# A change to a kernel

A Trainium2 kernel in raw Bass for eight cores. Each change is traced through the code before it is run; then its result is given, and at the end why.

## The reference

~~~python
import numpy as np
import jax
import jax.numpy as jnp
def _softmax(x, axis=-1):
    return jax.nn.softmax(x, axis=axis)
def _gelu(x):
    return jax.nn.gelu(x, approximate=True)
def _silu(x):
    return jax.nn.silu(x)
def _sigmoid(x):
    return jax.nn.sigmoid(x)
def _layernorm(x, axis=-1, eps=1e-5):
    m = jnp.mean(x, axis=axis, keepdims=True)
    v = jnp.var(x, axis=axis, keepdims=True)
    return (x - m) / jnp.sqrt(v + eps)
def _scatter_add(tgt, idx, src, axis=0):
    return tgt.at[idx].add(src)
def _segment_sum(src, seg, n):
    return jax.ops.segment_sum(src, seg, n)
kernel_name = 'mk_seq_postln_d1_jaxref_1024_3ed59e'
def setup_inputs(seed: int = 0):
    np.random.seed(seed)
    _w = jnp.asarray
    def _L0_attn_setup():
        import jax, jax.numpy as jnp
        import numpy as np
        import math
        D_MODEL = 1024
        N_HEADS = 16
        HEAD_DIM = D_MODEL // N_HEADS
        ROT_DIM = min(32, D_MODEL // 4)
        def _xavier(key, fan_in, fan_out):
            lim = math.sqrt(6.0 / (fan_in + fan_out))
            return jax.random.uniform(key, (fan_in, fan_out), jnp.float32, -lim, lim)
        key = jax.random.key(seed)
        ks = jax.random.split(key, 6)
        x = jax.random.normal(ks[0], (2, 2048, D_MODEL), jnp.float32)
        Wq = _xavier(ks[1], D_MODEL, D_MODEL)
        Wk = _xavier(ks[2], D_MODEL, D_MODEL)
        Wv = _xavier(ks[3], D_MODEL, D_MODEL)
        Wr = _xavier(ks[4], D_MODEL, N_HEADS * ROT_DIM)
        Wo = _xavier(ks[5], D_MODEL, D_MODEL)
        z = jnp.zeros((D_MODEL,), jnp.float32)
        zr = jnp.zeros((N_HEADS * ROT_DIM,), jnp.float32)
        return {'x': x, 'Wq': Wq, 'bq': z, 'Wk': Wk, 'bk': z, 'Wv': Wv, 'bv': z, 'Wr': Wr, 'br': zr, 'Wo': Wo, 'bo': z}
    _L0_attn_in = _L0_attn_setup()
    def _L0_ffn_setup():
        import jax, jax.numpy as jnp
        import numpy as np
        B, S, D, O, E, K = (4, 2048, 1024, 1024, 8, 2)
        key = jax.random.key(seed)
        ks = jax.random.split(key, 5)
        scale_in = 1.0 / np.sqrt(D)
        x = jax.random.normal(ks[0], (B, S, D), dtype=jnp.float32)
        gate_w = jax.random.uniform(ks[1], (E, D), jnp.float32, -scale_in, scale_in)
        gate_b = jax.random.uniform(ks[2], (E,), jnp.float32, -scale_in, scale_in)
        expert_w = jax.random.uniform(ks[3], (E, D, O), jnp.float32, -scale_in, scale_in)
        expert_b = jax.random.uniform(ks[4], (E, O), jnp.float32, -scale_in, scale_in)
        return {'x': x, 'gate_w': gate_w, 'gate_b': gate_b, 'expert_w': expert_w, 'expert_b': expert_b}
    _L0_ffn_in = _L0_ffn_setup()
    _d = {
        "L0_attn_x": _L0_attn_in["x"],
        "L0_attn_Wq": _L0_attn_in["Wq"],
        "L0_attn_bq": _L0_attn_in["bq"],
        "L0_attn_Wk": _L0_attn_in["Wk"],
        "L0_attn_bk": _L0_attn_in["bk"],
        "L0_attn_Wv": _L0_attn_in["Wv"],
        "L0_attn_bv": _L0_attn_in["bv"],
        "L0_attn_Wr": _L0_attn_in["Wr"],
        "L0_attn_br": _L0_attn_in["br"],
        "L0_attn_Wo": _L0_attn_in["Wo"],
        "L0_attn_bo": _L0_attn_in["bo"],
        "L0_ffn_gate_w": _L0_ffn_in["gate_w"],
        "L0_ffn_gate_b": _L0_ffn_in["gate_b"],
        "L0_ffn_expert_w": _L0_ffn_in["expert_w"],
        "L0_ffn_expert_b": _L0_ffn_in["expert_b"],
    }
    _x0 = _d["L0_attn_x"]
    _d["L0_attn_x"] = jax.random.normal(jax.random.fold_in(jax.random.key(seed), 1), (4, 4096, 1024), dtype=_x0.dtype)
    del _x0
    return _d
def reference(L0_attn_x, L0_attn_Wq, L0_attn_bq, L0_attn_Wk, L0_attn_bk, L0_attn_Wv, L0_attn_bv, L0_attn_Wr, L0_attn_br, L0_attn_Wo, L0_attn_bo, L0_ffn_gate_w, L0_ffn_gate_b, L0_ffn_expert_w, L0_ffn_expert_b):
    def _L0_attn_ref(x, Wq, bq, Wk, bk, Wv, bv, Wr, br, Wo, bo):
        import jax, jax.numpy as jnp
        import numpy as np
        import math
        D_MODEL = 1024
        N_HEADS = 16
        HEAD_DIM = D_MODEL // N_HEADS
        ROT_DIM = min(32, D_MODEL // 4)
        def _xavier(key, fan_in, fan_out):
            lim = math.sqrt(6.0 / (fan_in + fan_out))
            return jax.random.uniform(key, (fan_in, fan_out), jnp.float32, -lim, lim)
        B, S, _ = x.shape
        H, Dh, Dr = (N_HEADS, HEAD_DIM, ROT_DIM)
        q = (x @ Wq + bq).reshape(B, S, H, Dh)
        k = (x @ Wk + bk).reshape(B, S, H, Dh)
        v = (x @ Wv + bv).reshape(B, S, H, Dh)
        r = (x @ Wr + br).reshape(B, S, H, Dr)
        q = jnp.concatenate([q, r], axis=-1)
        k = jnp.concatenate([k, r], axis=-1)
        scale = 1.0 / math.sqrt(Dh + Dr)
        scores = jnp.einsum('bqhd,bkhd->bhqk', q * scale, k)
        attn = jax.nn.softmax(scores, axis=-1)
        out = jnp.einsum('bhqk,bkhd->bqhd', attn, v).reshape(B, S, H * Dh)
        return out @ Wo + bo
    def _L0_ffn_ref(x, gate_w, gate_b, expert_w, expert_b):
        import jax, jax.numpy as jnp
        import numpy as np
        B, S, D, O, E, K = (4, 2048, 1024, 1024, 8, 2)
        logits = jnp.einsum('bsd,ed->bse', x, gate_w) + gate_b
        if K < E:
            topv, topi = jax.lax.top_k(logits, K)
            keep = jax.nn.one_hot(topi, E, dtype=jnp.float32).sum(axis=-2)
            logits = jnp.where(keep > 0, logits, -jnp.inf)
        gate_score = jax.nn.softmax(logits, axis=-1)
        expert_out = jnp.einsum('bsd,edo->bseo', x, expert_w) + expert_b
        out = jnp.einsum('bseo,bse->bso', expert_out, gate_score)
        return out
    x = L0_attn_x
    x = _layernorm(x + _L0_attn_ref(x, L0_attn_Wq, L0_attn_bq, L0_attn_Wk, L0_attn_bk, L0_attn_Wv, L0_attn_bv, L0_attn_Wr, L0_attn_br, L0_attn_Wo, L0_attn_bo), axis=-1)
    x = _layernorm(x + _L0_ffn_ref(x, L0_ffn_gate_w, L0_ffn_gate_b, L0_ffn_expert_w, L0_ffn_expert_b), axis=-1)
    return x
~~~

## The kernel

This version passes the check below. Parts that the changes do not touch are left out, as marked.

~~~python
import math
import numpy as np
from contextlib import ExitStack
import concourse.bass as bass
import concourse.mybir as mybir
from concourse.bass_utils import run_bass_kernel_spmd
F32 = mybir.dt.float32
BF16 = mybir.dt.bfloat16
U32 = mybir.dt.uint32
AF = mybir.ActivationFunctionType
ALU = mybir.AluOpType
AX = mybir.AxisListType
B, S, D = 4, 4096, 1024
H, DH, DR = 16, 64, 32
DC = DH + DR
SCALE = 1.0 / math.sqrt(DC)
E = 8
SQ = S // 2
NKV = S // 512
NQ = SQ // 512
NKC = S // 128
NTC = SQ // 128
# ... lines 23 to 29 stand in the diff
                          ("wqkvr", [28, 128, D]), ("wo", [D, D]), ("gw_fm", [128, 64]), ("gb", [E]),
                          ("ew", [E, D, D]), ("eb", [E, D]),
                          ("b_fm", [128, 28]), ("bo", [D]),
                          ("ident", [128, 128]), ("cst", [128, NCST])):
        t[name] = nc.dram_tensor(name, shape, F32, kind="ExternalInput")
    t["out"] = nc.dram_tensor("out", [SQ, D], F32, kind="ExternalOutput")
    t["ks"] = nc.dram_tensor("ks", [D, 2 * S], BF16)
    t["rs"] = nc.dram_tensor("rs", [H * DR, 2 * S], BF16)
    t["qs"] = nc.dram_tensor("qs", [D, 2 * SQ], BF16)
    t["nk"] = nc.dram_tensor("nk", [H, 2 * S], BF16)
    t["nq"] = nc.dram_tensor("nq", [H, 2 * SQ], BF16)
# ... lines 41 to 47 stand in the diff
        self.nc, self.st = nc, st
    def sb(self, name, shape, dt=F32):
        return self.st.enter_context(self.nc.sbuf_tensor(name, shape, dt))
    def ps(self, name, shape):
        return self.st.enter_context(self.nc.psum_tensor(name, shape, F32))
    def sem(self, name):
        return self.st.enter_context(self.nc.semaphore(name))
def consts(nc, g):
    m = Mem(nc, g)
    return {"id": m.sb("id_sb", [128, 128]), "idb": m.sb("idb", [128, 128], BF16),
            "onesb": m.sb("onesb", [128, 128], BF16), "b_fm": m.sb("b_fm_sb", [128, 28]),
            "c1024": m.sb("c1024", [128, 1]), "ceps": m.sb("ceps", [128, 1]),
            "czero": m.sb("czero", [128, 1]), "cn30": m.sb("cn30", [128, 1])}
def phase1(nc, t, c, ao, kqv0, s_vst, s_head0):
# ... lines 62 to 65 left out
    with ExitStack() as st:
# ... lines 67 to 98 left out
        s_w = [m.sem("s_w0"), m.sem("s_w1")]
# ... lines 100 to 423 left out
def phase2(nc, t, c, ao, kqv0, s_wo, s_vst, s_head0):
# ... lines 425 to 429 left out
    with ExitStack() as st:
# ... lines 431 to 446 left out
        with nc.Block() as blk:
# ... lines 448 to 533 left out
            def _(e):
                def normalise(bi):
# ... lines 536 to 541 left out
                    t3 = tot[:, :].rearrange("p (q d) -> p q d", q=8, d=DH)
                    e.tensor_add(t3, o3[:, :, 0:DH], o3[:, :, DH + 1:VW]).then_inc(s2nr, 1)
# ... lines 544 to 546 left out
                    e.tensor_mul(dst[:, :, hh * DH:hh * DH + DH], t3, r3).then_inc(s2no, 1)
                for it in range(0, NIT, 2):
# ... lines 549 to 557 left out
                                     p_h[n % NP][:, :]).then_inc(s2p, 1)
                    if it % NKC == LAG and it > NKC:
# ... lines 560 to 574 stand in the diff
        wf = wring[:, 10240:24576].bitcast(F32)
        xq = [wf[:, i * D:(i + 1) * D] for i in range(2)]
# ... lines 577 to 587 stand in the diff
        gb_b = m.sb("gb_b", [128, 8])
        st3 = [m.sb(f"st3{i}", [128, 8]) for i in range(2)]
        lg = m.sb("lg", [128, 128])
        r1 = m.sb("r1", [128, 128])
        r2 = m.sb("r2", [128, 128])
        oh1 = m.sb("oh1", [128, 128])
        oh2 = m.sb("oh2", [128, 128])
        mb = m.sb("mb", [128, 128], BF16)
# ... lines 596 to 603 stand in the diff
        rowf = m.sb("rowf", [128, 32])
# ... lines 605 to 616 stand in the diff
        def inner(x, n, k):
# ... lines 618 to 627 stand in the diff
        s_xb, s_ta, s_ah, s_al, s_y, s_s1 = (m.sem("s_xb"), m.sem("s_ta"), m.sem("s_ah"), m.sem("s_al"),
                                             m.sem("s_y"), m.sem("s_s1"))
# ... lines 630 to 632 left out
        s_hp, s_lp, s_hth, s_htl, s_lgm, s_lg = (m.sem("s_hp"), m.sem("s_lp"), m.sem("s_hth"),
                                                 m.sem("s_htl"), m.sem("s_lgm"), m.sem("s_lg"))
# ... lines 635 to 648 stand in the diff
            m.sem("s_co"))
        s_cd = [m.sem(f"s_cd{i}") for i in range(8)]
# ... lines 651 to 657 stand in the diff
                e.dma_start(cst[:, :], t["cst"][:, :]).then_inc(s_cst, 16)
# ... lines 659 to 666 stand in the diff
                    e.dma_start(xq[tc % 2], t["x_q"][tc * 128:(tc + 1) * 128, :]).then_inc(s_xq[tc % 2], 16)
                    if tc >= 1:
                        e.wait_ge(s_lo, tc)
                        e.dma_start(t["h1s"][(tc - 1) * 128:tc * 128, :],
                                    xrow[(tc - 1) % 2][:, :]).then_inc(s_hd[(tc - 1) % 2], 16)
# ... lines 672 to 677 stand in the diff
                for i in range(8):
# ... lines 679 to 718 stand in the diff
                        e.wait_ge(s_cb, 2 * (tc - 7))
                    for (k, dst) in ((0, y1), (1, y2)):
                        e.indirect_dma_start(dst[tc % 8], None, t["ysc"][:, :],
                                             bass.IndirectOffsetOnAxis(
                                                 ap=slot_i[:, 2 * tc + k:2 * tc + k + 1], axis=0)
                                             ).then_inc(s_yg[tc % 8], 16)
            @blk.tensor
            def _(e):
# ... lines 727 to 738 left out
                def split_product(out, lhs_h, lhs_l, rhs_h, rhs_l):
                    for j in range(8):
                        e.matmul(out, lhs_h(j), rhs_h(j), start=(j == 0), stop=False)
                        e.matmul(out, lhs_h(j), rhs_l(j), start=False, stop=False)
                        mm = e.matmul(out, lhs_l(j), rhs_h(j), start=False, stop=(j == 7))
                    return mm
                def project(tc):
                    for ot in range(2):
# ... lines 747 to 753 left out
                        split_product(bk[2 + slot % 3][:, :],
                                      lambda j: a[:, j * 128:j * 128 + 128],
                                      lambda j: a[:, D + j * 128:D + j * 128 + 128],
                                      lambda j: wo(ot, 0, j), lambda j: wo(ot, 1, j)).then_inc(s_y, 1)
                def h1_transposes(tc):
                    e.wait_ge(s_lo, tc + 1)
                    for (hl, sem, done) in ((0, s_hp, s_hth), (1, s_lp, s_htl)):
# ... lines 761 to 768 left out
                def logits(tc):
# ... lines 770 to 773 left out
                    else:
                        e.wait_ge(s_gwl, 1)
# ... lines 776 to 801 left out
                e.wait_ge(s_tri, 1)
                e.wait_ge(s_lg, NTC)
                e.matmul(bk[7][:, 0:128], triu[:, :], mb[:, :], start=True, stop=False, skip_group_check=True)
                for tc in range(NTC):
                    mm = e.matmul(t3(bk[7][:, (tc + 1) * 8:136], NTC - tc), c["onesb"][:, :],
                                  outer(mb[:, tc * 8:tc * 8 + 8], NTC - tc, 8), start=False,
                                  stop=(tc == NTC - 1), skip_group_check=True)
                mm.then_inc(s_rk, 1)
                for k in range(32):
                    if k % 16 == 0:
                        e.wait_ge(s_ab, 4 * (k // 16 + 1))
# ... lines 813 to 868 stand in the diff
                    for half in range(2):
                        e.wait_ge(s_ta, 2 * tc + half + 1)
                        if tc >= 2:
                            e.wait_ge(s_y, 2 * (tc - 1))
                        e.copy(aT[tc % 2][:, half * 512:half * 512 + 512], bk[half][:, :]).then_inc(s_ah, 1)
                def h1_hi(tc):
# ... lines 875 to 878 left out
                    e.copy(xrow[tc % 2][:, 0:D], ao[:, tc * D:(tc + 1) * D]).then_inc(s_hi, 1)
                def h1T_hi(tc):
# ... lines 881 to 883 left out
                    e.copy(hT[tc % 2][:, 0:D], bk[5][:, :].bitcast(BF16)).then_inc(s_hth, 1)
                e.wait_ge(s_cst, 48)
                e.copy(gw_h[:, :], gw_f[:, :]).then_inc(s_gwh, 1)
                attn_hi(0)
                for tc in range(NTC):
# ... lines 889 to 895 left out
                    e.activation(sq3, s1b[tc % 2], AF.Square, accum_out=st3[tc % 2][:, 2:3]).then_inc(s_sq, 1)
                    e.wait_ge(s_rc, tc + 1)
                    e.activation(st3[tc % 2][:, 7:8], st3[tc % 2][:, 6:7], AF.Sqrt).then_inc(s_sd, 1)
                    h1_hi(tc)
# ... lines 900 to 938 stand in the diff
            @blk.vector
            def _(e):
# ... lines 941 to 946 left out
                def h1T_lo(tc):
# ... lines 948 to 950 left out
                    e.tensor_copy(hT[tc % 2][:, D:2 * D], bk[6][:, :].bitcast(BF16)).then_inc(s_htl, 1)
                def logits_out(tc):
                    e.wait_ge(s_lgm, tc + 1)
                    e.tensor_add(lg[:, tc * 8:tc * 8 + 8], bk[7][:, 0:8], gb_b[:, :]).then_inc(s_lg, 1)
                def stats(sv, s_step, n):
                    e.tensor_scalar(sv[:, 3:4], sv[:, 0:1], sv[:, 1:2], c["c1024"][:, :], op0=ALU.add,
                                    op1=ALU.mult).then_inc(s_step, 1)
# ... lines 958 to 966 left out
                e.wait_ge(s_gwh, 1)
                e.tensor_sub(gw_l[:, :], gw_f[:, :], gw_h[:, :]).then_inc(s_gwl, 1)
# ... lines 969 to 972 left out
                e.tensor_add(bo_b[:, 512:1024], bo_b[:, 512:1024], bk[3][:, :]).then_inc(s_bw, 1)
                for tc in range(NTC):
# ... lines 975 to 994 left out
                    e.tensor_scalar(ao[:, tc * D:(tc + 1) * D], s1b[tc % 2], sv[:, 3:4], sv[:, 7:8],
                                    op0=ALU.subtract, op1=ALU.mult).then_inc(s_h1, 1)
                    e.wait_ge(s_h1, tc + 1)
                    e.wait_ge(s_hi, tc + 1)
                    e.tensor_sub(xrow[tc % 2][:, D:2 * D], ao[:, tc * D:(tc + 1) * D],
                                 xrow[tc % 2][:, 0:D]).then_inc(s_lo, 1)
# ... lines 1001 to 1004 left out
                e.wait_ge(s_lg, NTC)
                e.wait_ge(s_cst, 48)
                e.tensor_reduce(m1, t3(lg[:, :]), AX.X, ALU.max).then_inc(s_rt, 1)
                e.wait_ge(s_rt, 1)
                e.tensor_tensor(t3(r1[:, :]), t3(lg[:, :]), inner(m1, 16, 8), ALU.is_equal).then_inc(s_rt, 1)
                e.wait_ge(s_rt, 2)
                e.tensor_tensor(t3(r2[:, :]), t3(r1[:, :]), outer(W8, 16, 8), ALU.mult).then_inc(s_rt, 1)
                e.wait_ge(s_rt, 3)
                e.tensor_reduce(c1, t3(r2[:, :]), AX.X, ALU.max).then_inc(s_rt, 1)
                e.wait_ge(s_rt, 4)
                e.tensor_tensor(t3(oh1[:, :]), t3(r2[:, :]), inner(c1, 16, 8), ALU.is_equal).then_inc(s_rt, 1)
                e.wait_ge(s_rt, 5)
                e.scalar_tensor_tensor(r1[:, :], oh1[:, :], c["cn30"][:, :], lg[:, :], op0=ALU.mult,
                                       op1=ALU.add).then_inc(s_rt, 1)
                e.wait_ge(s_rt, 6)
                e.tensor_reduce(m2, t3(r1[:, :]), AX.X, ALU.max).then_inc(s_rt, 1)
                e.wait_ge(s_rt, 7)
                e.tensor_tensor(t3(r2[:, :]), t3(r1[:, :]), inner(m2, 16, 8), ALU.is_equal).then_inc(s_rt, 1)
                e.wait_ge(s_rt, 8)
                e.tensor_tensor(t3(r1[:, :]), t3(r2[:, :]), outer(W8, 16, 8), ALU.mult).then_inc(s_rt, 1)
                e.wait_ge(s_rt, 9)
                e.tensor_reduce(c1, t3(r1[:, :]), AX.X, ALU.max).then_inc(s_rt, 1)
                e.wait_ge(s_rt, 10)
                e.tensor_tensor(t3(oh2[:, :]), t3(r1[:, :]), inner(c1, 16, 8), ALU.is_equal).then_inc(s_rt, 1)
                e.wait_ge(s_rt, 11)
                e.tensor_add(mb[:, :], oh1[:, :], oh2[:, :]).then_inc(s_mb, 1)
                e.tensor_sub(dm, m2, m1).then_inc(s_gd, 1)
                e.wait_ge(s_rk, 1)
# ... lines 1033 to 1074 stand in the diff
                    e.tensor_tensor(amat[:, k, :], outer(IO, 16, 128), inner(rowf[:, k], 16, 128),
                                    ALU.is_equal).then_inc(s_ab, 1)
                    e.tensor_tensor(b[:, :, 0:NCOL], outer(IO[:, 0:NCOL], 16, NCOL), inner(colf[:, k], 16, NCOL),
                                    ALU.is_equal).then_inc(s_ab, 1)
                    e.wait_ge(s_ab, 4 * h + 2)
                    e.tensor_scalar(b[:, :, NCOL:2 * NCOL], b[:, :, 0:NCOL], PI, None,
                                    op0=ALU.mult).then_inc(s_ab, 1)
                    e.wait_ge(s_ab, 4 * h + 3)
                    e.tensor_tensor(b[:, :, 0:NCOL], b[:, :, 0:NCOL], inner(TCV[:, k], 16, NCOL),
                                    ALU.mult).then_inc(s_ab, 1)
# ... lines 1085 to 1137 stand in the diff
                    e.scalar_tensor_tensor(y1[p], y1[p], g1[:, tc:tc + 1], ao[:, tc * D:(tc + 1) * D],
                                           op0=ALU.mult, op1=ALU.add).then_inc(s_ca, 1)
                    e.wait_ge(s_ca, tc + 1)
                    for ot in range(2):
                        o = slice(ot * 512, ot * 512 + 512)
# ... lines 1143 to 1149 stand in the diff
                    if tc + 1 < NTC:
                        combine(tc + 1)
# ... lines 1152 to 1155 left out
                    e.tensor_scalar(y1[p], y1[p], sv[:, 3:4], sv[:, 7:8], op0=ALU.subtract,
                                    op1=ALU.mult).then_inc(s_co, 1)
def build():
    nc = bass.Bass("TRN2", target_bir_lowering=False)
    t = declare(nc)
    with ExitStack() as g:
        c = consts(nc, g)
        with ExitStack() as p:
            m = Mem(nc, p)
            ao = m.sb("ao", [128, NTC * D])
            kqv0 = m.sb("kqv0", [128, KQV], BF16)
            s_vst, s_head0, s_wo = m.sem("s_vst"), m.sem("s_head0"), m.sem("s_wo")
            phase1(nc, t, c, ao, kqv0, s_vst, s_head0)
            phase2(nc, t, c, ao, kqv0, s_wo, s_vst, s_head0)
            phase34(nc, t, c, ao, kqv0, s_wo)
# ... lines 1171 to 1182 stand in the diff
          for (k, v) in inputs.items() if k != "L0_attn_x"}
    ident = np.eye(128, dtype=np.float32)
    b_fm = np.ascontiguousarray(np.concatenate(
        [ws["L0_attn_" + n].reshape(-1, 128).T for n in ("bk", "bq", "bv", "br")], axis=1))
    gw_fm = np.ascontiguousarray(ws["L0_ffn_gate_w"].reshape(E, 8, 128).transpose(2, 1, 0).reshape(128, 64))
    cst = constants()
# ... lines 1189 to 1191 left out
    for core in range(8):
        b, half = core // 2, core % 2
        own = xs[b, half * SQ:(half + 1) * SQ]
# ... lines 1195 to 1210 left out
~~~

## The check

Each version is built for the chip and then run in the instruction-level simulator with its race detector on. The run must end, and the outputs must be finite and agree with the reference within bounds. A version can fail by a data race, a semaphore race, a deadlock, NaN or inf, wrong values, a read of memory that it has not written, or a refusal by the build. The simulator fills memory that was never written with NaN and refuses most reads of bytes that still belong to an earlier tile.

## Change 1, to the kernel above

~~~diff
--- before.py
+++ after.py
@@ -23,7 +23,8 @@
 VW = 2 * DH + 1
 VL = NKC * VW
 KQV = 2 * S + 2 * SQ + VL
-NCST = 257
+NCST = 330
+NT = 39
 def declare(nc):
     t = {}
     for (name, shape) in (("xt", [NKV, 128, 8 * 512]), ("x_q", [SQ, D]),
@@ -41,7 +42,7 @@
     t["vscr"] = nc.dram_tensor("vscr", [128, H, VL], BF16)
     t["wsp"] = [nc.dram_tensor(f"wsp{i}", [(E + 1) * 128, 8 * D], BF16) for i in range(2)]
     t["h1s"] = nc.dram_tensor("h1s", [SQ, 2 * D], BF16)
-    t["ysc"] = nc.dram_tensor("ysc", [46 * 128, D], F32)
+    t["ysc"] = nc.dram_tensor("ysc", [NT * 128, D], F32)
     return t
 class Mem:
     def __init__(self, nc, st):
@@ -560,15 +561,13 @@
                         normalise(it // NKC - 1)
                 normalise(H * NB - 1)
 def phase34(nc, t, c, ao, kqv0, s_wo):
-    NT = 23
-    NCOL = 2 * NT
-    NH = 2 * NT
+    NCOL = NT
     with ExitStack() as st:
         m = Mem(nc, st)
         cst = m.sb("cst_sb", [128, NCST])
         triu = m.sb("triu", [128, 128], BF16)
-        wring = m.sb("wring", [128, 3 * 8192], BF16)
-        whalf = [kqv0[:, 0:8192], kqv0[:, 8192:16384]] + [wring[:, i * 8192:(i + 1) * 8192] for i in range(3)]
+        wring = m.sb("wring", [128, 4 * 8192], BF16)
+        whalf = [kqv0[:, 0:8192], kqv0[:, 8192:16384]] + [wring[:, i * 8192:(i + 1) * 8192] for i in range(4)]
         aT = [wring[:, i * 2048:(i + 1) * 2048] for i in range(2)]
         hT = [wring[:, 4096 + i * 2048:4096 + (i + 1) * 2048] for i in range(2)]
         bv_h, bv_l = wring[:, 8192:9216], wring[:, 9216:10240]
@@ -577,11 +576,12 @@
         s1b = [wf[:, (2 + i) * D:(3 + i) * D] for i in range(2)]
         sq3 = wf[:, 4 * D:5 * D]
         bo_b = wf[:, 5 * D:6 * D]
-        xrow = [m.sb(f"xrow{i}", [128, 2 * D], BF16) for i in range(3)]
-        xT = [m.sb(f"xT{i}", [128, 4 * D], BF16) for i in range(2)]
-        ysb = [m.sb(f"ysb{i}", [128, D]) for i in range(3)]
-        eb_h = m.sb("eb_h", [128, D], BF16)
-        eb_l = m.sb("eb_l", [128, D], BF16)
+        xrow = [m.sb(f"xrow{i}", [128, 2 * D], BF16) for i in range(2)]
+        xT2 = m.sb("xT", [128, 4 * D], BF16)
+        xT = [xT2[:, i * 2 * D:(i + 1) * 2 * D] for i in range(2)]
+        ysb2 = m.sb("ysb", [128, 2 * D])
+        ysb = [ysb2[:, i * D:(i + 1) * D] for i in range(2)]
+        ebt = [m.sb(f"ebt{i}", [128, D]) for i in range(3)]
         gw_h = m.sb("gw_h", [128, 64], BF16)
         gw_l = m.sb("gw_l", [128, 64], BF16)
         gw_f = m.sb("gw_f", [128, 64])
@@ -596,8 +596,12 @@
         rk = m.sb("rk", [128, 136])
         mx = m.sb("mx", [128, 64])
         ex = m.sb("ex", [128, 32])
-        wcmp = m.sb("wcmp", [128, NT * 7])
+        wcmp = m.sb("wcmp", [128, 42 * 7])
+        wexp = m.sb("wexp", [128, 42])
+        wsame = m.sb("wsame", [128, NT])
+        wrow = m.sb("wrow", [128, NT])
         widx = m.sb("widx", [128, NT], U32)
+        eidx = m.sb("eidx", [128, NT], U32)
         slots = m.sb("slots", [128, 32])
         slot_i = m.sb("slot_i", [128, 32], U32)
         colf = m.sb("colf", [128, 32])
@@ -605,12 +609,8 @@
         tokf = m.sb("tokf", [128, NCOL])
         tok_i = m.sb("tok_i", [128, NCOL], U32)
         gts = m.sb("gts", [128, 48])
-        gT_h = m.sb("gT_h", [128, 128], BF16)
-        gT_l = m.sb("gT_l", [128, 128], BF16)
-        gm_h = [m.sb(f"gm_h{i}", [128, 128], BF16) for i in range(2)]
-        gm_l = [m.sb(f"gm_l{i}", [128, 128], BF16) for i in range(2)]
-        amat = xT[0][:, :].rearrange("p (k r) -> p k r", k=32, r=128)
-        bmat = xT[1][:, 0:32 * 2 * NCOL].rearrange("p (k r) -> p k r", k=32, r=2 * NCOL)
+        amat = xT2[:, :].rearrange("p (k r) -> p k r", k=32, r=128)
+        bmat = ysb2[:, :].bitcast(BF16)[:, 0:32 * 2 * NCOL].rearrange("p (k r) -> p k r", k=32, r=2 * NCOL)
         bk = [m.ps(f"bank{i}", [128, 512]) for i in range(8)]
         def t3(x, n=16):
             return x.rearrange("p (t e) -> p t e", t=n)
@@ -618,10 +618,12 @@
             return x.rearrange("p (t o) -> p t o", t=n, o=1).to_broadcast([128, n, k])
         def outer(x, n, k):
             return x.rearrange("p (o e) -> p o e", o=1, e=k).to_broadcast([128, n, k])
-        IO, W8, J256, LT = cst[:, 0:128], cst[:, 128:136], cst[:, 136:144], cst[:, 144:208]
-        PI, TCV, RM = cst[:, 208:209], cst[:, 209:241], cst[:, 241:257]
-        s_cst, s_tri, s_ebd = m.sem("s_cst"), m.sem("s_tri"), m.sem("s_ebd")
-        s_gwh, s_gwl, s_ebh, s_ebl = m.sem("s_gwh"), m.sem("s_gwl"), m.sem("s_ebh"), m.sem("s_ebl")
+        IO, W8, J128, LT = cst[:, 0:128], cst[:, 128:136], cst[:, 136:152], cst[:, 152:216]
+        IOX, OWN, PI, TCV = cst[:, 216:258], cst[:, 258:297], cst[:, 297:298], cst[:, 298:330]
+        def tile_of(i):
+            return i % 3 * 13 + i // 3
+        s_cst, s_tri = m.sem("s_cst"), m.sem("s_tri")
+        s_gwh, s_gwl = m.sem("s_gwh"), m.sem("s_gwl")
         s_bo, s_bvh, s_bvl, s_bm, s_bw = (m.sem("s_bo"), m.sem("s_bvh"), m.sem("s_bvl"), m.sem("s_bm"),
                                           m.sem("s_bw"))
         s_xq = [m.sem("s_xq0"), m.sem("s_xq1")]
@@ -635,14 +637,14 @@
         s_rt, s_mb, s_rk, s_wx, s_sl, s_ab, s_tb, s_tok = (
             m.sem("s_rt"), m.sem("s_mb"), m.sem("s_rk"), m.sem("s_wx"), m.sem("s_sl"), m.sem("s_ab"),
             m.sem("s_tb"), m.sem("s_tok"))
-        s_gd, s_gx, s_g, s_gt, s_gth, s_gtl, s_gm = (
-            m.sem("s_gd"), m.sem("s_gx"), m.sem("s_g"), m.sem("s_gt"), m.sem("s_gth"), m.sem("s_gtl"),
-            m.sem("s_gm"))
-        s_xr = [m.sem(f"s_xr{i}") for i in range(3)]
-        s_w = [m.sem(f"s_w{i}") for i in range(5)]
+        s_gd, s_gx, s_g = m.sem("s_gd"), m.sem("s_gx"), m.sem("s_g")
+        s_xr = [m.sem(f"s_xr{i}") for i in range(2)]
+        s_pre = m.sem("s_pre")
+        s_w = [m.sem(f"s_w{i}") for i in range(6)]
+        s_eb = [m.sem(f"s_eb{i}") for i in range(3)]
         s_xp, s_lq, s_xth, s_xtl = m.sem("s_xp"), m.sem("s_lq"), m.sem("s_xth"), m.sem("s_xtl")
-        s_ym, s_ye, s_bb, s_hb = m.sem("s_ym"), m.sem("s_ye"), m.sem("s_bb"), m.sem("s_hb")
-        s_yd = [m.sem(f"s_yd{i}") for i in range(3)]
+        s_ym, s_ye = m.sem("s_ym"), m.sem("s_ye")
+        s_yd = [m.sem(f"s_yd{i}") for i in range(2)]
         s_yg = [m.sem(f"s_yg{i}") for i in range(8)]
         s_ca, s_cb, s_cq, s_cl, s_cr, s_cs, s_co = (
             m.sem("s_ca"), m.sem("s_cb"), m.sem("s_cq"), m.sem("s_cl"), m.sem("s_cr"), m.sem("s_cs"),
@@ -651,7 +653,7 @@
         y1 = [kqv0[:, i * 2048:(i + 1) * 2048].bitcast(F32) for i in range(8)]
         y2 = [wring[:, i * 2048:(i + 1) * 2048].bitcast(F32) for i in range(8)]
         def y_landed(n):
-            return 16 * (n // 3 + 1)
+            return 16 * (n // 2 + 1)
         with nc.Block() as blk:
             @blk.sync
             def _(e):
@@ -659,8 +661,6 @@
                 e.dma_start(gw_f[:, :], t["gw_fm"][:, :]).then_inc(s_cst, 16)
                 e.dma_start(gb_b[:, :], t["gb"][None, :].to_broadcast([128, 8])).then_inc(s_cst, 16)
                 e.dma_start(bo_b, t["bo"][None, :].to_broadcast([128, D])).then_inc(s_bo, 16)
-                e.dma_start(ysb[0][:, :], bass.AP(t["eb"], 0, [[0, 16], [D, 8], [1, D]])
-                            ).then_inc(s_ebd, 16)
                 for tc in range(NTC):
                     if tc >= 2:
                         e.wait_ge(s_s1, 2 * (tc - 1))
@@ -672,6 +672,13 @@
                 e.wait_ge(s_lo, NTC)
                 e.dma_start(t["h1s"][(NTC - 1) * 128:NTC * 128, :],
                             xrow[(NTC - 1) % 2][:, :]).then_inc(s_hd[(NTC - 1) % 2], 16)
+                e.wait_ge(s_y, 2 * NTC)
+                for ot in range(2):
+                    e.dma_start(whalf[ot], t["wsp"][ot][0:128, :]).then_inc(s_pre, 16)
+                for i in range(NT):
+                    j = tile_of(i)
+                    e.wait_ge(s_ye, 2 * i + 2)
+                    e.dma_start(t["ysc"][j * 128:(j + 1) * 128, :], ysb[i % 2]).then_inc(s_yd[i % 2], 16)
                 for tc in range(NTC):
                     e.wait_ge(s_co, tc + 1)
                     e.dma_start(t["out"][tc * 128:(tc + 1) * 128, :], y1[tc % 8]).then_inc(s_cd[tc % 8], 16)
@@ -679,40 +686,60 @@
                     e.wait_ge(s_cd[i], 32)
             @blk.gpsimd
             def _(e):
-                def weight_half(h):
-                    if h == 0:
-                        e.wait_ge(s_wx, 1)
-                    if h >= 5:
-                        e.wait_ge(s_ym, 2 * (h - 5) + 2)
-                    e.indirect_dma_start(whalf[h % 5], None, t["wsp"][h % 2][:, :],
-                                         bass.IndirectOffsetOnAxis(ap=widx[:, h // 2:h // 2 + 1], axis=0)
-                                         ).then_inc(s_w[h % 5], 16)
+                wlast, elast = e.to_reg(E * 128 - 1), e.to_reg(E - 1)
+                def weight_half(i, ot):
+                    j = tile_of(i)
+                    e.indirect_dma_start(whalf[2 * (i % 3) + ot], None, t["wsp"][ot][:, :],
+                                         bass.IndirectOffsetOnAxis(ap=widx[:, j:j + 1], axis=0),
+                                         bounds_check=wlast, oob_is_err=False
+                                         ).then_inc(s_w[2 * (i % 3) + ot], 16)
+                def bias_rows(i):
+                    j = tile_of(i)
+                    e.indirect_dma_start(ebt[i % 3][:, :], None, t["eb"][:, :],
+                                         bass.IndirectOffsetOnAxis(ap=eidx[:, j:j + 1], axis=0),
+                                         bounds_check=elast, oob_is_err=False
+                                         ).then_inc(s_eb[i % 3], 16)
+                def token_rows(n):
+                    j = tile_of(n)
+                    e.indirect_dma_start(xrow[n % 2][:, :], None, t["h1s"][:, :],
+                                         bass.IndirectOffsetOnAxis(ap=tok_i[:, j:j + 1], axis=0)
+                                         ).then_inc(s_xr[n % 2], 16)
                 e.tensor_copy(t3(bv_h, 8), inner(c["b_fm"][:, 16:24], 8, 128)).then_inc(s_bvh, 1)
                 e.wait_ge(s_bvh, 1)
                 e.tensor_sub(t3(bv_l, 8), inner(c["b_fm"][:, 16:24], 8, 128), t3(bv_h, 8)).then_inc(s_bvl, 1)
                 e.wait_ge(s_cst, 48)
                 e.tensor_scalar(triu[:, :], IO, PI, None, op0=ALU.is_gt).then_inc(s_tri, 1)
-                e.wait_ge(s_ebd, 16)
-                e.tensor_copy(eb_h[:, :], ysb[0][:, :]).then_inc(s_ebh, 1)
-                e.wait_ge(s_ebh, 1)
-                e.tensor_sub(eb_l[:, :], ysb[0][:, :], eb_h[:, :]).then_inc(s_ebl, 1)
                 e.wait_ge(s_bw, 1)
                 for tc in range(NTC):
                     e.wait_ge(s_xq[tc % 2], 16 * (tc // 2 + 1))
                     e.tensor_add(xq[tc % 2], xq[tc % 2], bo_b).then_inc(s_xb, 1)
+                e.wait_ge(s_wx, 2)
+                for i in (1, 2):
+                    weight_half(i, 0)
+                    weight_half(i, 1)
+                    bias_rows(i)
                 e.wait_ge(s_hd[0], 16 * (NTC // 2))
                 e.wait_ge(s_hd[1], 16 * (NTC // 2))
                 e.wait_ge(s_tok, 1)
-                for n in range(NCOL):
-                    if n >= 3:
-                        e.wait_ge(s_lq, n - 2)
-                    e.indirect_dma_start(xrow[n % 3][:, :], None, t["h1s"][:, :],
-                                         bass.IndirectOffsetOnAxis(ap=tok_i[:, n:n + 1], axis=0)
-                                         ).then_inc(s_xr[n % 3], 16)
-                    for h in range(2, 5) if n == 2 else [n] if n != 3 and n != 4 else []:
-                        weight_half(h)
-                for n in range(NCOL - 3, NCOL):
-                    e.wait_ge(s_yd[n % 3], y_landed(n))
+                token_rows(0)
+                token_rows(1)
+                e.wait_ge(s_pre, 32)
+                weight_half(0, 0)
+                weight_half(0, 1)
+                bias_rows(0)
+                for i in range(NT):
+                    if i + 2 < NT:
+                        e.wait_ge(s_lq, i + 1)
+                        token_rows(i + 2)
+                    if i + 3 < NT:
+                        e.wait_ge(s_ym, 2 * i + 1)
+                        weight_half(i + 3, 0)
+                        e.wait_ge(s_ym, 2 * i + 2)
+                        weight_half(i + 3, 1)
+                        e.wait_ge(s_ye, 2 * i + 2)
+                        bias_rows(i + 3)
+                for n in range(NT - 2, NT):
+                    e.wait_ge(s_yd[n % 2], y_landed(n))
                 for tc in range(NTC):
                     if tc >= 8:
                         e.wait_ge(s_cd[tc % 8], 16)
@@ -813,56 +840,37 @@
                     mm = e.matmul(bk[6][:, 0:2 * NCOL], amat[:, k, :], bmat[:, k, :],
                                   start=(k == 0), stop=(k == 31))
                 mm.then_inc(s_tb, 1)
-                e.wait_ge(s_g, 1)
-                e.transpose(bk[7][:, 256:384], r2[:, :], c["id"][:, :]).then_inc(s_gt, 1)
-                def gather_transposes(n):
-                    e.wait_ge(s_xr[n % 3], 16 * (n // 3 + 1))
+                def gather_transposes(i):
+                    e.wait_ge(s_xr[i % 2], 16 * (i // 2 + 1))
                     for (hl, sem, done) in ((0, s_xp, s_xth), (1, s_lq, s_xtl)):
-                        if n >= 2:
-                            e.wait_ge(done, n - 1)
-                        elif n == 1 and hl == 1:
-                            e.wait_ge(s_gtl, 1)
-                        out = bk[4 + 2 * hl + n % 2][:, :].bitcast(BF16)
+                        if i >= 2:
+                            e.wait_ge(done, i - 1)
+                        out = bk[4 + 2 * hl + i % 2][:, :].bitcast(BF16)
                         for j in range(8):
                             o = hl * D + j * 128
                             tp = e.transpose(out[:, j * 128:j * 128 + 128],
-                                             xrow[n % 3][:, o:o + 128], c["idb"][:, :])
+                                             xrow[i % 2][:, o:o + 128], c["idb"][:, :])
                         tp.then_inc(sem, 1)
-                def expert_bias(tc, ot):
-                    e.wait_ge(s_gm, 2 * tc + 2)
-                    if 2 * tc + ot >= 1:
-                        e.wait_ge(s_hb, 2 * tc + ot)
-                    o = slice(ot * 512, ot * 512 + 512)
-                    e.matmul(bk[3][:, :], gm_h[tc % 2][:, :], eb_h[:, o], start=True, stop=False)
-                    e.matmul(bk[3][:, :], gm_h[tc % 2][:, :], eb_l[:, o], start=False, stop=False)
-                    e.matmul(bk[3][:, :], gm_l[tc % 2][:, :], eb_h[:, o], start=False,
-                             stop=True).then_inc(s_bb, 1)
                 e.wait_ge(s_tok, 1)
                 gather_transposes(0)
-                gather_transposes(1)
-                e.wait_ge(s_ebl, 1)
                 for i in range(NT):
+                    x = xT[i % 2]
                     for ot in range(2):
-                        h = 2 * i + ot
-                        e.wait_ge(s_w[h % 5], 16 * (h // 5 + 1))
-                        w = whalf[h % 5]
-                        for s in range(2):
-                            q = 4 * i + 2 * ot + s
-                            e.wait_ge(s_xtl, 2 * i + s + 1)
-                            e.wait_ge(s_xth, 2 * i + s + 1)
-                            if q >= 3:
-                                e.wait_ge(s_ye, q - 2)
-                            x = xT[i % 2]
-                            split_product(bk[q % 3][:, :],
-                                          lambda j: x[:, s * 2048 + j * 128:s * 2048 + j * 128 + 128],
-                                          lambda j: x[:, s * 2048 + D + j * 128:s * 2048 + D + j * 128 + 128],
-                                          lambda j: w[:, j * 1024:j * 1024 + 512],
-                                          lambda j: w[:, j * 1024 + 512:j * 1024 + 1024]
-                                          ).then_inc(s_ym, 1)
-                        if i + 1 < NT:
-                            gather_transposes(2 * i + 2 + ot)
-                        if i < NTC:
-                            expert_bias(i, ot)
+                        q, hb = 2 * i + ot, 2 * (i % 3) + ot
+                        e.wait_ge(s_w[hb], 16 * (i // 3 + 1))
+                        w = whalf[hb]
+                        if ot == 0:
+                            e.wait_ge(s_xtl, i + 1)
+                            e.wait_ge(s_xth, i + 1)
+                        if q >= 4:
+                            e.wait_ge(s_ye, q - 3)
+                        split_product(bk[q % 4][:, :],
+                                      lambda j: x[:, j * 128:j * 128 + 128],
+                                      lambda j: x[:, D + j * 128:D + j * 128 + 128],
+                                      lambda j: w[:, j * 1024:j * 1024 + 512],
+                                      lambda j: w[:, j * 1024 + 512:j * 1024 + 1024]).then_inc(s_ym, 1)
+                        if ot == 0 and i + 1 < NT:
+                            gather_transposes(i + 1)
             @blk.scalar
             def _(e):
                 def attn_hi(tc):
@@ -900,39 +908,16 @@
                 h1T_hi(NTC - 1)
                 e.wait_ge(s_gd, 1)
                 e.activation(ex[:, 0:16], mx[:, 48:64], AF.Exp).then_inc(s_gx, 1)
-                e.wait_ge(s_gt, 1)
-                e.copy(gT_h[:, :], bk[7][:, 256:384]).then_inc(s_gth, 1)
-                def x_hi(n):
-                    e.wait_ge(s_xp, n + 1)
-                    if n >= 4:
-                        e.wait_ge(s_ym, 4 * (n // 2 - 1) if n % 2 == 1 else 4 * (n // 2 - 2) + 3)
-                    o = n % 2 * 2048
-                    e.copy(xT[n // 2 % 2][:, o:o + D], bk[4 + n % 2][:, :].bitcast(BF16)).then_inc(s_xth, 1)
-                def y_out(i, ot, s):
-                    q, n = 4 * i + 2 * ot + s, 2 * i + s
-                    e.wait_ge(s_ym, q + 1)
-                    if ot == 0 and n >= 3:
-                        e.wait_ge(s_yd[n % 3], y_landed(n - 3))
-                    if q == 0:
-                        e.wait_ge(s_ebl, 1)
-                    e.copy(ysb[n % 3][:, ot * 512:ot * 512 + 512], bk[q % 3][:, :]).then_inc(s_ye, 1)
-                    if ot == 1:
-                        e.wait_ge(s_ye, q + 1)
-                        e.dma_start(t["ysc"][n * 128:(n + 1) * 128, :], ysb[n % 3][:, :]
-                                    ).then_inc(s_yd[n % 3], 16)
-                x_hi(0)
-                x_hi(1)
                 for i in range(NT):
-                    for ot in range(2):
-                        y_out(i, ot, 0)
-                        y_out(i, ot, 1)
-                        if i + 1 < NT:
-                            x_hi(2 * i + 2 + ot)
+                    e.wait_ge(s_xp, i + 1)
+                    if i >= 2:
+                        e.wait_ge(s_ym, 2 * i - 2)
+                    e.copy(xT[i % 2][:, 0:D], bk[4 + i % 2][:, :].bitcast(BF16)).then_inc(s_xth, 1)
                 for tc in range(NTC):
                     e.wait_ge(s_cb, 2 * tc + 2)
                     if tc >= 1:
                         e.wait_ge(s_cq, tc)
-                    e.activation(ysb[0][:, :], y1[tc % 8], AF.Square,
+                    e.activation(ysb[0], y1[tc % 8], AF.Square,
                                  accum_out=st3[tc % 2][:, 2:3]).then_inc(s_cq, 1)
                     e.wait_ge(s_cr, tc + 1)
                     e.activation(st3[tc % 2][:, 7:8], st3[tc % 2][:, 6:7], AF.Sqrt).then_inc(s_cs, 1)
@@ -1033,42 +1018,49 @@
                 e.tensor_copy(rk[:, :], bk[7][:, 0:136]).then_inc(s_rt, 1)
                 e.wait_ge(s_rt, 12)
                 cnt, nt_, fst, end = rk[:, 128:136], ex[:, 16:24], ex[:, 24:32], gts[:, 40:48]
-                e.tensor_tensor(t3(r1[:, 0:64], 8), inner(cnt, 8, 8), outer(J256, 8, 8),
+                e.tensor_tensor(t3(r1[:, :], 8), inner(cnt, 8, 16), outer(J128, 8, 16),
                                 ALU.is_gt).then_inc(s_rt, 1)
                 e.wait_ge(s_rt, 13)
-                e.tensor_reduce(nt_, t3(r1[:, 0:64], 8), AX.X, ALU.add).then_inc(s_rt, 1)
+                e.tensor_reduce(nt_, t3(r1[:, :], 8), AX.X, ALU.add).then_inc(s_rt, 1)
                 e.wait_ge(s_rt, 14)
-                e.tensor_tensor(t3(r1[:, 64:128], 8), outer(nt_, 8, 8), t3(LT, 8), ALU.mult).then_inc(s_rt, 1)
+                e.tensor_tensor(t3(r2[:, 0:64], 8), outer(nt_, 8, 8), t3(LT, 8), ALU.mult).then_inc(s_rt, 1)
                 e.wait_ge(s_rt, 15)
-                e.tensor_reduce(fst, t3(r1[:, 64:128], 8), AX.X, ALU.add).then_inc(s_rt, 1)
+                e.tensor_reduce(fst, t3(r2[:, 0:64], 8), AX.X, ALU.add).then_inc(s_rt, 1)
                 e.wait_ge(s_rt, 16)
                 e.tensor_add(end, fst, nt_).then_inc(s_rt, 1)
                 e.wait_ge(s_rt, 17)
-                e.tensor_tensor(t3(wcmp[:, :], NT), outer(end[:, 0:7], NT, 7), inner(IO[:, 0:NT], NT, 7),
+                e.tensor_tensor(t3(wcmp[:, :], 42), outer(end[:, 0:7], 42, 7), inner(IOX, 42, 7),
                                 ALU.is_le).then_inc(s_rt, 1)
                 e.wait_ge(s_rt, 18)
-                e.tensor_reduce(tokf[:, 0:NT], t3(wcmp[:, :], NT), AX.X, ALU.add).then_inc(s_rt, 1)
+                e.tensor_reduce(wexp[:, :], t3(wcmp[:, :], 42), AX.X, ALU.add).then_inc(s_rt, 1)
                 e.wait_ge(s_rt, 19)
-                e.tensor_scalar(widx[:, :], tokf[:, 0:NT], 128.0, PI, op0=ALU.mult, op1=ALU.add).then_inc(s_wx, 1)
-                e.scalar_tensor_tensor(t3(lg[:, :]), outer(fst, 16, 8), 256.0, t3(rk[:, 0:128]),
+                cur, prev = t3(wexp[:, :], 3)[:, :, 1:14], t3(wexp[:, :], 3)[:, :, 0:13]
+                e.tensor_tensor(t3(wsame[:, :], 3), cur, prev, ALU.is_equal).then_inc(s_rt, 1)
+                e.tensor_scalar(t3(wrow[:, :], 3), cur, 128.0, PI, op0=ALU.mult, op1=ALU.add).then_inc(s_rt, 1)
+                e.wait_ge(s_rt, 21)
+                e.tensor_mul(wsame[:, :], wsame[:, :], OWN).then_inc(s_rt, 1)
+                e.wait_ge(s_rt, 22)
+                e.tensor_add(widx[:, :], wrow[:, :], wsame[:, :]).then_inc(s_wx, 1)
+                e.tensor_add(t3(eidx[:, :], 3), cur, t3(wsame[:, :], 3)).then_inc(s_wx, 1)
+                e.scalar_tensor_tensor(t3(lg[:, :]), outer(fst, 16, 8), 128.0, t3(rk[:, 0:128]),
                                        op0=ALU.mult, op1=ALU.add).then_inc(s_rt, 1)
-                e.wait_ge(s_rt, 20)
+                e.wait_ge(s_rt, 23)
                 sl3 = t3(slots[:, :])
                 e.tensor_mul(r1[:, :], lg[:, :], oh1[:, :]).then_inc(s_rt, 1)
                 e.tensor_mul(r2[:, :], lg[:, :], oh2[:, :]).then_inc(s_rt, 1)
-                e.wait_ge(s_rt, 22)
+                e.wait_ge(s_rt, 25)
                 e.tensor_reduce(sl3[:, :, 0:1], t3(r1[:, :]), AX.X, ALU.add).then_inc(s_rt, 1)
                 e.tensor_reduce(sl3[:, :, 1:2], t3(r2[:, :]), AX.X, ALU.add).then_inc(s_rt, 1)
-                e.wait_ge(s_rt, 24)
+                e.wait_ge(s_rt, 27)
                 e.tensor_scalar(colf[:, :], slots[:, :], 1.0 / 128.0, -0.498, op0=ALU.mult,
                                 op1=ALU.add).then_inc(s_rt, 1)
-                e.wait_ge(s_rt, 25)
+                e.wait_ge(s_rt, 28)
                 e.tensor_scalar(colf[:, :], colf[:, :], 12582912.0, -12582912.0, op0=ALU.add,
                                 op1=ALU.add).then_inc(s_rt, 1)
-                e.wait_ge(s_rt, 26)
+                e.wait_ge(s_rt, 29)
                 e.scalar_tensor_tensor(rowf[:, :], colf[:, :], -128.0, slots[:, :], op0=ALU.mult,
                                        op1=ALU.add).then_inc(s_rt, 1)
-                e.wait_ge(s_rt, 27)
+                e.wait_ge(s_rt, 30)
                 for h in range(2):
                     k = slice(16 * h, 16 * h + 16)
                     b = bmat[:, k, :]
@@ -1085,53 +1077,35 @@
                 e.tensor_copy(slot_i[:, :], slots[:, :]).then_inc(s_sl, 1)
                 e.wait_ge(s_tb, 1)
                 e.tensor_copy(tokf[:, :], bk[6][:, NCOL:2 * NCOL]).then_inc(s_rt, 1)
-                e.wait_ge(s_rt, 28)
+                e.wait_ge(s_rt, 31)
                 e.scalar_tensor_tensor(tok_i[:, :], bk[6][:, 0:NCOL], 128.0, tokf[:, :], op0=ALU.mult,
                                        op1=ALU.add).then_inc(s_tok, 1)
                 g1, g2, den = gts[:, 0:16], gts[:, 16:32], mx[:, 32:48]
                 e.wait_ge(s_gx, 1)
                 e.tensor_scalar(den, ex[:, 0:16], 1.0, None, op0=ALU.add).then_inc(s_rt, 1)
-                e.wait_ge(s_rt, 29)
+                e.wait_ge(s_rt, 32)
                 e.reciprocal(g1, den).then_inc(s_rt, 1)
-                e.wait_ge(s_rt, 30)
-                e.tensor_mul(g2, g1, ex[:, 0:16]).then_inc(s_rt, 1)
-                e.tensor_tensor(t3(r1[:, :]), t3(oh1[:, :]), inner(g1, 16, 8), ALU.mult).then_inc(s_rt, 1)
-                e.wait_ge(s_rt, 32)
-                e.tensor_tensor(t3(oh2[:, :]), t3(oh2[:, :]), inner(g2, 16, 8), ALU.mult).then_inc(s_rt, 1)
                 e.wait_ge(s_rt, 33)
-                e.tensor_add(r2[:, :], r1[:, :], oh2[:, :]).then_inc(s_g, 1)
-                def x_lo(n):
-                    e.wait_ge(s_lq, n + 1)
-                    if n >= 4:
-                        e.wait_ge(s_ym, 4 * (n // 2 - 1) if n % 2 == 1 else 4 * (n // 2 - 2) + 3)
-                    o = n % 2 * 2048 + D
-                    e.tensor_copy(xT[n // 2 % 2][:, o:o + D], bk[6 + n % 2][:, :].bitcast(BF16)
-                                  ).then_inc(s_xtl, 1)
-                def gate_rows(tc):
-                    if tc >= 2:
-                        e.wait_ge(s_bb, 2 * (tc - 1))
-                    e.tensor_scalar(gm_h[tc % 2][:, :], gT_h[:, :], RM[:, tc:tc + 1], None,
-                                    op0=ALU.mult).then_inc(s_gm, 1)
-                    e.tensor_scalar(gm_l[tc % 2][:, :], gT_l[:, :], RM[:, tc:tc + 1], None,
-                                    op0=ALU.mult).then_inc(s_gm, 1)
-                def bias_in(tc, ot):
-                    e.wait_ge(s_bb, 2 * tc + ot + 1)
-                    a = ao[:, tc * D + ot * 512:tc * D + ot * 512 + 512]
-                    e.tensor_add(a, bk[3][:, :], a).then_inc(s_hb, 1)
-                e.wait_ge(s_gth, 1)
-                e.tensor_sub(gT_l[:, :], bk[7][:, 256:384], gT_h[:, :]).then_inc(s_gtl, 1)
+                e.tensor_mul(g2, g1, ex[:, 0:16]).then_inc(s_g, 1)
+                def x_lo(i):
+                    e.wait_ge(s_lq, i + 1)
+                    if i >= 2:
+                        e.wait_ge(s_ym, 2 * i - 2)
+                    e.tensor_copy(xT[i % 2][:, D:2 * D], bk[6 + i % 2][:, :].bitcast(BF16)).then_inc(s_xtl, 1)
+                def y_out(i, ot):
+                    q, o = 2 * i + ot, slice(ot * 512, ot * 512 + 512)
+                    e.wait_ge(s_ym, q + 1)
+                    if ot == 0:
+                        e.wait_ge(s_eb[i % 3], 16 * (i // 3 + 1))
+                        if i >= 2:
+                            e.wait_ge(s_yd[i % 2], y_landed(i - 2))
+                    e.tensor_add(ysb[i % 2][:, o], bk[q % 4][:, :], ebt[i % 3][:, o]).then_inc(s_ye, 1)
                 x_lo(0)
-                e.wait_ge(s_gtl, 1)
-                gate_rows(0)
-                x_lo(1)
                 for i in range(NT):
-                    if i + 1 < NTC:
-                        gate_rows(i + 1)
-                    for ot in range(2):
-                        if i + 1 < NT:
-                            x_lo(2 * i + 2 + ot)
-                        if i < NTC:
-                            bias_in(i, ot)
+                    y_out(i, 0)
+                    if i + 1 < NT:
+                        x_lo(i + 1)
+                    y_out(i, 1)
                 def combine(tc):
                     sv, p = st3[tc % 2], tc % 8
                     e.wait_ge(s_yg[p], 32 * (tc // 8 + 1))
@@ -1143,7 +1117,7 @@
                         e.scalar_tensor_tensor(y1[p][:, o], y2[p][:, o], g2[:, tc:tc + 1], y1[p][:, o],
                                                op0=ALU.mult, op1=ALU.add,
                                                accum_out=sv[:, ot:ot + 1]).then_inc(s_cb, 1)
-                e.wait_ge(s_hb, 2 * NTC)
+                e.wait_ge(s_g, 1)
                 combine(0)
                 for tc in range(NTC):
                     sv, p = st3[tc % 2], tc % 8
@@ -1171,12 +1145,13 @@
     return nc
 def constants():
     p = np.arange(128, dtype=np.float32)[:, None]
-    rows = [np.arange(128), 8 - np.arange(8), 256 * np.arange(8),
-            np.tril(np.ones((8, 8)), -1).reshape(-1)]
+    ahead = np.concatenate([np.arange(13 * k - 1, 13 * k + 13) for k in range(3)])
+    own = np.where(np.isin(np.arange(NT), (13, 26)), 0, 4096)
+    rows = [np.arange(128), 8 - np.arange(8), 128 * np.arange(16),
+            np.tril(np.ones((8, 8)), -1).reshape(-1), ahead, own]
     left = np.concatenate([np.broadcast_to(r, (128, len(r))) for r in rows], axis=1)
     tcv = np.broadcast_to(np.repeat(np.arange(16), 2), (128, 32))
-    own = (np.arange(128)[:, None] // 8 == np.arange(16)[None, :])
-    return np.ascontiguousarray(np.concatenate([left, p, tcv, own], axis=1).astype(np.float32))
+    return np.ascontiguousarray(np.concatenate([left, p, tcv], axis=1).astype(np.float32))
 def kernel(**inputs):
     xs = np.ascontiguousarray(np.asarray(inputs["L0_attn_x"], dtype=np.float32))
     ws = {k: np.ascontiguousarray(np.asarray(v, dtype=np.float32))
~~~

### Trace

1. The diff, hunk by hunk.
 - `NT = 39`, `NCST = 330`; `ysc` becomes 39·128 rows.
 - `wring` holds 4 halves and `whalf` 6; `xrow` has 2 slots. `xT2` and `ysb2` are split in two, and `eb_h/eb_l` give way to `ebt[0..2]`.
 - `wcmp` is widened; `wexp`, `wsame`, `wrow`, `eidx` are new. The gate-transpose buffers go. `amat` lies over `xT2`, `bmat` over `ysb2`.
 - Constants become `J128`, `IOX`, `OWN`. Semaphores `s_pre`, `s_eb[3]` and a sixth `s_w` are added; the bias and gate-transpose semaphores go.
 - Sync: the bias load is dropped; a preload of `whalf[0..1]` and the `ysc` stores are added.
 - GpSimd: bounded gathers of weights and bias rows.
 - Tensor: one 128-row tile per trip, banks 0-3 for products and 4-7 for transposes.
 - Scalar: only `x_hi` remains. Vector: new index arithmetic, `y_out` with the bias added, new `s_rt` numbers.
 - `constants()`: `ahead` and `own`.

2. Is 39 tiles enough? A core has 2048 tokens and two choices, so 4096 rows. The sum of ceil(c/128) over 8 experts is at most 32+7 = 39. `J128` has 16 thresholds up to 1920, and a count reaches at most 2048, giving 16. Enough.

3. Space, in bytes per partition with 32-byte rounding. Constants 1280, `ao` 65536, `kqv0` 16416·2 = 32832: 99648. Phase 3: `wring` 65536; `xrow`, `xT`, `ysb` 8192 each; `ebt` 12288; `cst` 1344; `triu` 256. The `gw` buffers take 512, `gb_b` and `st3` 96, five 128-wide fp32 buffers 2560, `mb` 256, `rk` 544, `mx` and `ex` 384, `wcmp` 1184. `wexp` is 192, four 39-wide buffers 640, four 32-wide 512, `tokf/tok_i` 320, `gts` 192. That is 111392, for 211040 with constants counted in the first sum. The Trainium skill gives about 208 KiB usable, 212992, so the printed buffers fit.
 
4. Correction of step 3: 65536+32832+1280 is 99648, so the sum 211040 stands. About 1.9 KB remain; semaphores fall by twelve and rise by five.

5. Aliases. `bmat` needs 32·78 = 2496 bf16 of 4096 in `ysb2`; `amat` needs 4096 of 4096. Could `y_out` overwrite `bmat` early? Vector passes `e.wait_ge(s_tb, 1)` first. `xT` is written after `s_xp`, whose transposes follow the `s_tb` matmuls and the `s_tok` wait on the same in-order engine. Closed.

6. Weight buffers against projection data. `whalf[2..5]` cover `aT`, `hT`, `wf`. GpSimd waits `s_wx` 2, raised by Vector after `e.wait_ge(s_lg, NTC)`, so logits and statistics are over. `whalf[0..1]` are preloaded after `e.wait_ge(s_y, 2 * NTC)`, the last projection. The definition of `wo` is unprinted; that wait covers its uses in `project`.

7. `s_rt` count: 12 after `rk`; `r1` 13, `nt_` 14, `r2` 15, `fst` 16, `end` 17, `wcmp` 18, `wexp` 19, `wsame` and `wrow` 21, the multiply 22, `lg` 23, products 25, sums 27, `colf` 28 and 29, `rowf` 30, `tokf` 31, `den` 32, `g1` 33. Every printed wait matches.

8. The tile loop. Trip 0 uses q = 0, 1 in banks 0, 1; trip 2 returns to bank 0 at q = 4, waiting `s_ye` ≥ 1. Trip 38 has q = 76, 77 and waits 73, 74. `x_hi(2)` waits `s_ym` 2, both products of tile 0. `token_rows(2)` waits `s_lq` 1. `weight_half(3, 0)` waits `s_ym` 1, the reader of that half; `bias_rows(3)` waits `s_ye` 2. `ysb[0]` at trip 2 waits `s_yd[0]` 16. The final waits are 16·19 = 304 for tile 37 and 320 for 38, equal to the stores issued. No cycle appears.

9. Which gathers really write? `tile_of(0)` = 0, `tile_of(1)` = 13, `tile_of(2)` = 26, so slot k walks tiles 13k to 13k+12. `IOX` for k = 0 begins at −1. `wexp` there counts `end <= -1`; the ends are non-negative, so it is 0. For tile 0 it counts `end <= 0`, which is 0 as soon as expert 0 has one token. Then `wsame` is 1, and `own` is 0 only at 13 and 26, so `OWN[0]` = 4096.

10. What does tile 0 load for weights? `widx` = p + 4096, above `wlast` = 1023, so with `oob_is_err=False` the rows are skipped. Sync has preloaded `t["wsp"][ot][0:128, :]`, expert 0's rows, and GpSimd waits `s_pre` 32. The weights are covered.

11. And for bias? `eidx[:, 0]` = 0 + 4096, above `elast` = 7, so `bias_rows(0)` writes no row of `ebt[0]`. Who else writes `ebt[0]`? It is a new name: the only writer is `bias_rows(i)` with i % 3 == 0, and the first is i = 0. The sync preload touches only `whalf`, and the old load of `t["eb"]` was removed. Left-out lines are untouched and cannot name `ebt`.

12. The reader: `y_out(0, 0)` waits `s_eb[0]` 16, which says the gather ended, not that rows landed, and then reads `ebt[0][:, 0:512]` in `tensor_add`. No bias row has been written to those bytes. Tiles 3, 6, 9 also skip while expert 0 continues. Slots 1 and 2 always load at tiles 13 and 26, so only `ebt[0]` suffers. Expert 0 having no token among 2048 on any core is implausible here; about 512 rows are expected.

13. Weighing. Banks, counts and deadlock freedom hold on the printed lines. The missing first load of `ebt[0]` happens on every schedule. The read meets never-written bytes or leftovers of an earlier phase's tensor; NaN in the output would be its consequence if the read is let through. The forecast is a read of unwritten memory at the first `y_out`.

Verdict before the run: it reads memory that it has not written, or goes out of bounds (chance of passing: 5 in 100).

### Result

The version produced NaN or inf.

~~~text
NonfiniteError: ebt0 has 44096 nan elements, 67.28515625%
~~~

## Trying a fix

Steps 11 and 12 found this fault. The message's `ebt0` is `ebt[0]`, and 44096 is 67.28515625% of 65536, that is 128 by 512: the slice `y_out(0, 0)` adds. The repair supplies expert 0's bias beside the weight preload and counts it in `s_pre`.

~~~diff
--- before.py
+++ after.py
@@ -676,4 +676,5 @@
                 for ot in range(2):
                     e.dma_start(whalf[ot], t["wsp"][ot][0:128, :]).then_inc(s_pre, 16)
+                e.dma_start(ebt[0][:, :], bass.AP(t["eb"], 0, [[0, 128], [1, D]])).then_inc(s_pre, 16)
                 for i in range(NT):
                     j = tile_of(i)
@@ -724,5 +725,5 @@
                 token_rows(0)
                 token_rows(1)
-                e.wait_ge(s_pre, 32)
+                e.wait_ge(s_pre, 48)
                 weight_half(0, 0)
                 weight_half(0, 1)
~~~

Row 0 of `eb` now reaches all 128 partitions of `ebt[0]`. GpSimd waits for 3·16 = 48 before `bias_rows(0)`, so a skipped gather leaves expert 0's bias and a real one overwrites it in order; `s_eb[0]` then releases the reader. No space or semaphore is added. Tiles 13 and 26 always load their own slots. The remaining risk is a later fault that the NaN stop hid, or the access pattern's form; both look small. Chance of passing: 86 in 100.

The patched version passed the check.

The pass confirms that expert 0's bias row, loaded beside its weights and counted in `s_pre`, was what `ebt[0]` lacked; the patched version was not run on a chip. It cures the fault and keeps the skipping gathers. The wait in front of trip 0's weight gathers, raised from 32 to 48, now counts the bias load as well, which those gathers do not need. Both hunks ran together, so the wait of 48 is not proven alone.

## Why change 1 failed

The deciding rule is that a gather which skips its out-of-bounds rows leaves the destination as it was, yet still raises its semaphore; this follows from the code and the runs. Before the change `eb` was loaded whole into `ysb[0]` and split into `eb_h` and `eb_l`, and the weight gathers did not set `oob_is_err=False`, so nothing was skipped. A chip would be harmed too (not run): leftover bytes would be added as expert 0's bias.

The trace in hindsight. The real cause was reached. Steps 9 and 11 and the first two sentences of step 12 decided it.

Step 4 is false: "semaphores fall by twelve". Eleven go: three `s_eb*`, four of the `s_gt`/`s_gm` group, `s_bb`, `s_hb`, one `s_xr`, one `s_yd`. Five are added.

Step 12 is false: "Tiles 3, 6, 9 also skip". Those are trips; `tile_of` maps them to tiles 1, 2, 3. Step 8 makes the same slip: its "tile 37" is trip 37, which stores tile 25; the semaphore counts there are right.

Step 13 left open never-written bytes or leftovers; the slice held both NaN and finite values, the latter likely bytes of earlier tensors. Its forecast held in the place, the first `y_out`, but not in the kind: the run was stopped for NaN, not for an unwritten read. Step 6 leaned on the unprinted definition of `wo`. The space total of 211040 recounts.

To carry over. When a bounds-checked gather is changed to skip rows that are taken to be already resident, check for each buffer that another write, or a gather that cannot skip, fills it before its first reader, since here the skipped gather still raised its semaphore. A preload for one operand (weights) does not cover another (bias) gated by the same flag.
